# A change to a kernel

A Trainium2 kernel in raw Bass. Each change is traced through the code before it is run; then its result is given, and at the end why.

## The inputs

From the reference program:

~~~python
kernel_name = 'mk_gnn_resnorm_d4_gnn_r8_1c951b'
~~~

The reference program's inputs, by name, type and shape:

~~~text
x: float32 [12500, 32]
src: int32 [400000]
dst: int32 [400000]
edge_attr_3: float32 [400000, 3]
edge_weight: float32 [400000]
L0_gnn_W: float32 [32, 32]
L0_gnn_b: float32 [32]
L1_gnn_w: float32 [4, 32, 32]
L1_gnn_fc_w: float32 [1, 64]
L1_gnn_fc_b: float32 [1]
L1_gnn_bias: float32 [32]
L3_gnn_w1: float32 [1, 64]
L3_gnn_b1: float32 [64]
L3_gnn_w2: float32 [64, 384]
L3_gnn_b2: float32 [384]
~~~

## The kernel

This version passes the check below. Parts that the changes do not touch are left out, as marked.

~~~python
from contextlib import ExitStack, contextmanager
from math import pi, sqrt
import concourse.bass as bass
from concourse import mybir
F32 = mybir.dt.float32
I32 = mybir.dt.int32
U16 = mybir.dt.uint16
BF16 = mybir.dt.bfloat16
ALU = mybir.AluOpType
ACT = mybir.ActivationFunctionType
AX = mybir.AxisListType
P = 128
NODES = 12500
EDGES = 400000
F = 32
HEADS = 4
HIDDEN = 64
RADIAL = 384
BINS = -(-NODES // P)
LAST = NODES - (BINS - 1) * P
COLS = EDGES // P
PER = 4
GROUP = P * PER
SLOTS = 4
PIECES = {"by_dst": 2, "by_src": 1}
# ... lines 26 to 28 left out
TURNS = {name: turns_for(pieces) for name, pieces in PIECES.items()}
HALVES, PIECE, COLUMNS = PIECES["by_dst"], GROUP // PIECES["by_dst"], PER // PIECES["by_dst"]
TABLE = P * -(-max(TURNS[n] * SLOTS * PIECES[n] for n in PIECES) // P)
# ... lines 32 to 44 stand in the diff
@contextmanager
def stage(nc, k):
    made = []
    def sem(name):
        made.append(nc.alloc_semaphore(name))
        return made[-1]
    k.sem = sem
# ... lines 52 to 55 left out
SRC_DEEP = 8
SRC_PASSES = TURNS["by_src"] * SLOTS // SRC_DEEP
# ... lines 58 to 61 left out
        self.engine, self.semaphore, self.n = engine, semaphore, 0
    def restart(self):
        self.engine.sem_clear(self.semaphore)
        self.n = 0
    def step(self, instruction):
        instruction.then_inc(self.semaphore, 1)
        self.n += 1
        return self.n
    def wait(self, n=None):
        self.engine.wait_ge(self.semaphore, self.n if n is None else n)
def spread(ap, axis, n):
    ap = ap.unsqueeze(axis)
    shape = list(ap.shape)
    shape[axis] = n
    return ap.broadcast_to(shape)
def loop(engine, first, end):
    return engine.bass.Fori(first, end, engines=[engine.engine], head_slot={engine.engine: 0})
# ... lines 79 to 85 left out
def node_rows(table):
    whole = table[0:(BINS - 1) * P, :].rearrange("(b p) f -> p b f", p=P)
    return whole, table[(BINS - 1) * P:NODES, :]
def setup(nc, k):
    with stage(nc, k) as ctx:
        made = k.sem("constants_made")
        cleared = k.sem("constants_cleared")
        padded = k.sem("last_bin_cleared")
        loaded = k.sem("setup_loaded")
        block = ctx.enter_context(nc.Block())
# ... lines 96 to 112 left out
        def _(dve):
            dve.memset(k.x[:, BINS - 1, :], 0.0).then_inc(padded, 1)
            dve.wait_ge(made, 6)
            dve.tensor_scalar(k.half_less[:], k.iota[:], -1.0, 0.5, ALU.mult, ALU.add).then_inc(padded, 1)
            dve.wait_ge(padded, 2)
        @block.sync
        def _(sp):
# ... lines 120 to 133 left out
            sp.dma_start(k.w3[HIDDEN:HIDDEN + 1, :],
                         k.in_b3b.rearrange("(a r) -> a r", a=1)).then_inc(loaded, 16)
            sp.wait_ge(loaded, 16 * 13)
def pack_edges(nc, k, q):
    CHUNKS = 5
    CHUNK = COLS // CHUNKS
    with stage(nc, k) as ctx:
        attr = ctx.enter_context(nc.sbuf_tensor("attr", [P, CHUNK, 3], F32))
# ... lines 142 to 148 stand in the diff
        in_order = ctx.enter_context(nc.psum_tensor("order_flags", [P, 512], F32))
        chunk_loaded = k.sem("chunk_loaded")
        src_loaded, dst_loaded, next_loaded = (k.sem(n) for n in ("src_loaded", "dst_loaded", "next_loaded"))
# ... lines 152 to 155 left out
        bins_ready, counted, counts_found = (k.sem(n) for n in ("bins_ready", "counted", "counts_found"))
        summed, order_found, order_summed = (k.sem(n) for n in ("summed", "order_found", "order_summed"))
        table_made, table_stored, table_loaded = (k.sem(n) for n in ("table_made", "table_stored", "table_loaded"))
        own, count_steps = k.sem("pack_steps"), k.sem("count_steps")
        tail_made = k.sem("tail_made")
        tail_stored = k.sem("tail_stored")
        block = ctx.enter_context(nc.Block())
# ... lines 163 to 166 left out
        def _(sp):
            sp.dma_start(k.place_i[:], dst_in).then_inc(dst_loaded, 16)
            sp.dma_start(key[:], k.in_src.rearrange("(p t) -> p t", p=P)).then_inc(src_loaded, 16)
            sp.wait_ge(next_cleared, 1)
            sp.dma_start(next_key[0:P - 1, :], dst_in[1:P, 0:1], allow_slow_non_contiguous=True).then_inc(next_loaded, 16)
            for c in range(CHUNKS):
                if c:
# ... lines 174 to 185 stand in the diff
            pool.memset(next_key[:], 1 << 20).then_inc(next_cleared, 1)
# ... lines 187 to 192 stand in the diff
            for c in range(CHUNKS):
                act.wait_ge(squares_summed, c + 1)
                act.activation(norm[:, 1, :], norm[:, 0, :], ACT.Sqrt).then_inc(root_taken, 1)
                count_bins(act, k, q, count_steps, (BINS + 1) * c // CHUNKS, (BINS + 1) * (c + 1) // CHUNKS)
            act.sem_inc(counted, 1)
        @block.tensor
        def _(pe):
            pe.wait_ge(order_found, 1)
            pe.matmul(in_order[:, 0:1], k.ones[:], ends[:, 3:4], start=True, stop=True).then_inc(order_summed, 1)
            pe.wait_ge(counts_found, 1)
            sum_counts(pe, k, q, sums, summed)
# ... lines 204 to 253 left out
    def sb(n, shape, dt=F32):
        return ctx.enter_context(nc.sbuf_tensor(f"{name}_{n}", shape, dt))
# ... lines 256 to 258 left out
    q.count, q.total, q.start, q.first = (sb(n, [P, BINS]) for n in ("count", "total", "start", "first"))
# ... lines 260 to 263 left out
    q.entry = sb("entry_made", [P, 3, TCOLS], I32)
# ... lines 265 to 271 left out
def count_bins(act, k, q, steps, first=0, end=BINS + 1):
# ... lines 273 to 349 left out
def keep_places(dve, s, q):
    s.wait()
    s.step(dve.copy_predicated(q.place[:], q.mine[:], q.running[:]))
def place_bin(dve, s, k, q, b):
    mark_bin(dve, s, q, k.iota[:, bass.ds(b, 1)])
# ... lines 355 to 376 stand in the diff
ROUNDS = COLS // RUN
def scatter_memory(nc, k, ctx, width, name):
    m = Memory()
    m.index = [ctx.enter_context(nc.sbuf_tensor(f"{name}_index{s}", [P, HALF[s]], I32)) for s in range(2)]
    m.row = [ctx.enter_context(nc.sbuf_tensor(f"{name}_row{s}", [P, HALF[s], width], F32)) for s in range(2)]
    m.staged = [k.sem(f"{name}_staged{s}") for s in range(2)]
    m.written = [k.sem(f"{name}_written{s}") for s in range(2)]
    return m
def stage_rows(sp, k, m, rows):
    def fetch(i, s):
        at = i * RUN + AT[s]
# ... lines 388 to 395 left out
def write_rows(pool, m, table):
    with loop(pool, 0, ROUNDS):
        for s in range(2):
            pool.wait_ge(m.staged[s], 32)
            pool.sem_clear(m.staged[s])
            for j in range(HALF[s]):
                pool.indirect_dma_start(
                    table, bass.IndirectOffsetOnAxis(ap=m.index[s][:, j:j + 1], axis=0),
                    m.row[s][:, j, :], None).then_inc(m.written[s], 16)
    for s in range(2):
        pool.wait_ge(m.written[s], 16 * HALF[s] * ROUNDS)
def order_by_dst(nc, k, q):
    with stage(nc, k) as ctx:
# ... lines 409 to 415 stand in the diff
        @block.sync
        def _(sp):
# ... lines 418 to 433 stand in the diff
            with dve.If(in_order(dve)):
                dve.nop()
            with dve.Else():
                s.step(dve.memset(q.place[:], 0.0))
                s.wait()
                with loop(dve, 0, BINS) as b:
                    place_bin(dve, s, k, q, b)
                s.restart()
# ... lines 442 to 458 stand in the diff
        @block.tensor
        def _(pe):
            tensor(pe)
        @block.scalar
        def _(act):
            scalar(act)
def values(nc, engine, row, first, n, most):
    return nc.values_load_multi_w_load_instructions(
        row[:, bass.ds(first, n)], engines=[engine], min_val=0, max_val=most,
        skip_runtime_bounds_check_because="the table is made within these bounds")[1]
def load_pieces(nc, sp, k, i, s, rows, loaded):
    at = values(nc, mybir.EngineType.SP, k.entry["by_dst"][0:1, 0, :], (i * SLOTS + s) * HALVES, HALVES, EDGES)
# ... lines 471 to 475 left out
DEEP = 8
PASSES = TURNS["by_dst"] * SLOTS // DEEP
# ... lines 478 to 482 left out
def all_turns(engine, one_turn):
    one_turn(0, False)
    with loop(engine, 1, PASSES) as i:
        one_turn(i, True)
# ... lines 487 to 492 left out
def group_columns(i, s):
    return bass.ds((i * DEEP + s) * PER, PER)
def weighted_sum(nc, k, table, q):
    width = F + 1
    with stage(nc, k) as ctx:
        def sb(n, shape, dt):
            return [ctx.enter_context(nc.sbuf_tensor(f"weighted_{n}{s}", shape, dt)) for s in range(DEEP)]
        def sem(n):
            return [k.sem(f"weighted_{n}{s}") for s in range(DEEP)]
        rows = sb("rows", [P, PER, BY_DST], F32)
        far = sb("far", [P, PER, F], F32)
# ... lines 504 to 508 left out
        extra = ctx.enter_context(nc.psum_tensor("weighted_extra", [P, 512], F32))
        iota = extra[:, 0:P]
        sums = extra[:, P:3 * P].rearrange("p (c n) -> p c n", c=2)
        rows_in = sem("rows_in")
        gathered = sem("gathered")
        hot_ready = sem("hot_ready")
# ... lines 515 to 520 stand in the diff
                "table_stored", "table_loaded", "count_steps", "sort_steps"))
        ones_set, spots_loaded = k.sem("weighted_ones_set"), k.sem("weighted_spots_loaded")
        spots = ctx.enter_context(nc.sbuf_tensor("weighted_spots", [1, TABLE], I32))
        own = k.sem("weighted_vector_steps")
        zeroed = k.sem("weighted_zeroed")
        iota_set = k.sem("weighted_iota_set")
        copied = k.sem("weighted_copied")
        begun = k.sem("weighted_begun")
        closed = k.sem("weighted_closed")
        block = ctx.enter_context(nc.Block())
# ... lines 531 to 542 stand in the diff
                    if again:
                        sp.wait_ge(added[s], i)
                    for h in range(HALVES):
                        sp.dma_start(rows[s][:, h * COLUMNS:(h + 1) * COLUMNS, :],
                                     k.edges_by_dst[bass.ds(at[s * HALVES + h], PIECE), :].rearrange(
                                         "(p j) w -> p j w", p=P)).then_inc(rows_in[s], 16)
                    if again and s == DEEP // 2:
# ... lines 550 to 556 stand in the diff
                pool.sem_clear(begun)
                for s in range(DEEP):
                    pool.wait_ge(rows_in[s], (i + 1) * (16 * HALVES))
                    pool.sem_inc(begun, 1)
# ... lines 561 to 566 left out
        def _(dve):
# ... lines 568 to 591 left out
            def one_turn(i, again, place=None):
                for s in range(DEEP):
                    select(i, s, again)
                    if place is not None:
                        at, step = place * RANKS + s // SLOTS, s % SLOTS
                        if step == 0:
                            mark_bin(dve, sort, q, iota[:, bass.ds(at, 1)])
                        elif step == 1:
                            rank_bin(dve, sort, iota[:, 1:2], q, q.first[:, bass.ds(at, 1)])
# ... lines 601 to 606 stand in the diff
            sort.restart()
            dve.wait_ge(counted, 1)
            find_counts(dve, sort, q)
            dve.sem_inc(counts_found, 1)
            dve.wait_ge(summed, 1)
            make_table(dve, sort, k, q, sums, "by_src")
# ... lines 613 to 623 stand in the diff
                            total[:, 0:BINS // PER_BANK, 0:PER_BANK * width]).then_inc(copied, 1)
            dve.tensor_copy(k.sums[:, full * width:],
                            total[:, BINS // PER_BANK, 0:(BINS - full) * width]).then_inc(copied, 1)
            dve.wait_ge(copied, 2)
        @block.tensor
        def _(pe):
            pe.wait_ge(zeroed, 1)
            open_sums(pe, total, zeros)
            def one_turn(i):
# ... lines 633 to 690 left out
def hop_sum(nc, k, table):
    name = f"hop_{k.hops}"
    k.hops += 1
    with stage(nc, k) as ctx:
        def sb(n, shape, dt):
            return [ctx.enter_context(nc.sbuf_tensor(f"{name}_{n}{s}", shape, dt)) for s in range(DEEP)]
        def sem(n):
            return [k.sem(f"{name}_{n}{s}") for s in range(DEEP)]
        index = sb("index", [P, PER], I32)
        far = sb("far", [P, PER, F], F32)
# ... lines 701 to 703 left out
        iota = ctx.enter_context(nc.psum_tensor(f"{name}_iota", [P, 512], F32))[:, 0:P]
        index_ready, gathered, hot_ready, added = (sem(n) for n in ("index_ready", "gathered", "hot_ready", "added"))
        zeroed = k.sem(f"{name}_zeroed")
        iota_set = k.sem(f"{name}_iota_set")
        copied = k.sem(f"{name}_copied")
        begun = k.sem(f"{name}_begun")
        closed = k.sem(f"{name}_closed")
        block = ctx.enter_context(nc.Block())
        @block.scalar
        def _(act):
            def one_turn(i, again):
                for s in range(DEEP):
                    if again:
                        act.wait_ge(added[s], i)
                    act.copy(index[s][:], k.source[:, group_columns(i, s)]).then_inc(index_ready[s], 1)
            all_turns(act, one_turn)
# ... lines 720 to 736 left out
            def one_turn(i, again):
                for s in range(DEEP):
                    if again:
                        dve.wait_ge(added[s], i)
                    dve.tensor_tensor(hot[s][:], spread(iota, 1, PER), spread(k.local[:, group_columns(i, s)], 2, P),
                                      ALU.is_equal).then_inc(hot_ready[s], 1)
# ... lines 743 to 749 left out
        def _(pe):
            pe.wait_ge(zeroed, 1)
            open_sums(pe, total, zeros)
            with loop(pe, 0, PASSES) as i:
                at = values(nc, mybir.EngineType.PE, k.entry["by_dst"][0:1, 1, :], i * (DEEP * HALVES),
                            DEEP * HALVES, BINS - 1)
                for s in range(DEEP):
                    pe.wait_ge(hot_ready[s], i + 1)
                    pe.wait_ge(gathered[s], (i + 1) * (16 * PER))
                    for j in range(PER):
                        last = pe.matmul(total[:].rearrange("p n c -> p (n c)")[
                                             :, bass.ds(at[s * HALVES + j // COLUMNS] * F, F)],
# ... lines 762 to 767 stand in the diff
    staged = ctx.enter_context(nc.sbuf_tensor(f"{name}_staged", [P, BATCH, depth], F32))
    turned = ctx.enter_context(nc.sbuf_tensor(f"{name}_turned", [depth, BATCH, P], F32))
    turned_ps = ctx.enter_context(nc.psum_tensor(f"{name}_turned_ps", [P, 8 * P], F32))
    out = ctx.enter_context(nc.psum_tensor(f"{name}_out", [P, 512], F32))
    rows_staged, rows_turned, copied, multiplied = sem("rows_staged"), sem("rows_turned"), sem("copied"), sem("multiplied")
    own = sem("steps")
# ... lines 774 to 803 left out
        block = ctx.enter_context(nc.Block())
        @block.vector
        def _(dve):
            vector(dve)
        @block.tensor
        def _(pe):
            tensor(pe)
        @block.scalar
        def _(act):
            scalar(act)
def normalize_parts(nc, k, ctx, name, before=None, after=None):
# ... lines 815 to 818 left out
    own = k.sem(f"{name}_steps")
    variance_ready = k.sem(f"{name}_variance_ready")
    deviation_ready = k.sem(f"{name}_deviation_ready")
    ready = k.sem(f"{name}_rows_ready")
# ... lines 823 to 848 left out
def normalize(nc, k, name, before=None, after=None, store=()):
    with stage(nc, k) as ctx:
        vector, scalar, ready = normalize_parts(nc, k, ctx, name, before, after)
        stored = k.sem(f"{name}_rows_stored")
        block = ctx.enter_context(nc.Block())
        @block.vector
        def _(dve):
            vector(dve)
        @block.scalar
        def _(act):
            scalar(act)
        @block.sync
        def _(sp):
            sp.wait_ge(ready, 1)
            for n, (table, rows) in enumerate(store):
                whole, last = node_rows(table)
                sp.dma_start(whole, rows[:, 0:BINS - 1, :]).then_inc(stored, 16)
                sp.dma_start(last, rows[0:LAST, BINS - 1, :]).then_inc(stored, 16)
            if store:
                sp.wait_ge(stored, 32 * len(store))
def first_update_parts(nc, k, ctx):
# ... lines 870 to 894 left out
    def scores_finish(dve, s, i, out):
        s.step(dve.tensor_scalar(k.own_score[:, bass.ds(i * BATCH, BATCH), :], out[:, :, 0:HEADS],
                                 k.fcb[:], None, ALU.add))
        s.step(dve.tensor_copy(k.far_rows[:, bass.ds(i * BATCH, BATCH), F + 1:F + 1 + HEADS],
# ... lines 899 to 910 stand in the diff
        scores[1](pe)
        bound[1](pe)
    def scalar(act):
# ... lines 914 to 924 stand in the diff
    extreme = ctx.enter_context(nc.sbuf_tensor("extreme", [2 * HEADS, 1], F32))
    width = ctx.enter_context(nc.sbuf_tensor("score_width", [P, HEADS + 1], F32))
    reach = ctx.enter_context(nc.sbuf_tensor("score_reach", [P, BINS, HEADS], F32))
    turned = ctx.enter_context(nc.psum_tensor("extremes_turned", [P, 512], F32))
    overall = ctx.enter_context(nc.psum_tensor("extremes_overall", [P, 512], F32))
    own, found, in_rows, reduced, shared = (k.sem(n) for n in (
# ... lines 931 to 964 left out
def attend(nc, k):
    W = F + 1
    def turn(i, slot, of):
        return i * (SRC_DEEP // of) + slot // of + 1
    with stage(nc, k) as ctx:
        def sb(n, shape, dt, count):
# ... lines 971 to 977 stand in the diff
        node_terms = sb("node_terms", [P, 2 * HEADS], F32, 2)
        rescale = sb("rescale", [P, HEADS], F32, 2)
        scaled = ctx.enter_context(nc.sbuf_tensor("att_scaled", [P, HEADS, W], F32))
        masked_ps = ctx.enter_context(nc.psum_tensor("att_masked_ps", [P, HEADS, PER * P], F32))
# ... lines 982 to 988 stand in the diff
        maximum_taken = sem("maximum_taken", 1)[0]
        hot_in_psum, hot_copied = sem("hot_in_psum", 2), sem("hot_copied", 2)
        terms_ready, terms_spread = sem("terms_ready", 2), sem("terms_spread", 2)
        terms_read = sem("terms_read", 1)[0]
# ... lines 993 to 999 stand in the diff
        b_score = sb("b_score", [P, 2, PER, HEADS], F32, SLOTS)
# ... lines 1001 to 1003 left out
        hot_turned, local, score, share, message = (
# ... lines 1005 to 1011 left out
        block = ctx.enter_context(nc.Block())
# ... lines 1013 to 1039 stand in the diff
            dve.memset(k.maximum[:], -BIG).then_inc(cleared, 1)
            dve.wait_ge(cleared, 2)
            for c in range(2):
                dve.sem_inc(part_free[c], 1)
# ... lines 1044 to 1051 stand in the diff
                own_steps.step(dve.tensor_tensor(hot[c][:], spread(k.iota[:], 1, PER),
# ... lines 1053 to 1059 stand in the diff
                dve.tensor_tensor(masked[c][:], spread(absent[c][:], 2, HEADS),
                                  spread(far[s][:, :, W:W + HEADS], 3, P), ALU.add).then_inc(masked_ready[c], 1)
# ... lines 1062 to 1210 left out
        def bounded_vector(dve):
            steps = Steps(dve, own)
            step, wait = steps.step, steps.wait
            step(dve.memset(k.attention[:], 0.0))
            wait()
# ... lines 1216 to 1228 stand in the diff
                                              far[s % SRC_DEEP][:, :, W:W + HEADS], ALU.add))
# ... lines 1230 to 1280 left out
            def one_turn(i, first, last):
                steps.restart()
                at = [None, None, None, *bins(0, SRC_DEEP - 3)] if first else bins(i * SRC_DEEP - 3, SRC_DEEP)
                for s in range(SRC_DEEP):
                    one_group(i, s, groups=min(s + 1, SLOTS) if first else SLOTS, at=at[s])
                wait()
# ... lines 1287 to 1325 left out
            def one_turn(i, first, last):
                at = [None, *bins(0, SRC_DEEP - 1)] if first else bins(i * SRC_DEEP - 1, SRC_DEEP)
                for s in range(SRC_DEEP):
                    if not (first and s < 1):
                        spread_terms(i, s - 1, at[s])
                    turn_hot(i, s)
                    if not (first and s < 2):
                        sum_nodes(i, s - 2)
# ... lines 1334 to 1339 left out
        def bounded_scalar(act):
# ... lines 1341 to 1348 left out
            def one_turn(i, first, last):
                for s in range(SRC_DEEP):
                    copy_hot(i, s)
                    if not (first and s < 1):
                        exponents(i, s - 1)
# ... lines 1354 to 1356 left out
            return engine.value_load(k.bounded[0:1, 0:1], min_val=0, max_val=1) == 1
# ... lines 1358 to 1366 stand in the diff
                bounded_vector(dve)
            with dve.Else():
                general_vector(dve)
        @block.tensor
        def _(pe):
            with pe.If(bounded(pe)):
                bounded_tensor(pe)
            with pe.Else():
                general_tensor(pe)
        @block.scalar
        def _(act):
            with act.If(bounded(act)):
                bounded_scalar(act)
            with act.Else():
                general_scalar(act)
def attention_update(nc, k):
    W = F + 1
# ... lines 1384 to 1401 left out
        block = ctx.enter_context(nc.Block())
        @block.vector
        def _(dve):
            dve.tensor_scalar(k.degree[:], k.degree[:], 1.0, None, ALU.add).then_inc(degree_ready, 1)
            dve.wait_ge(root_ready, 1)
            dve.reciprocal(k.inverse[:], k.degree_root[:]).then_inc(inverse_ready, 1)
            dve.wait_ge(inverse_ready, 1)
        @block.scalar
        def _(act):
            act.wait_ge(degree_ready, 1)
            act.activation(k.degree_root[:], k.degree[:], ACT.Sqrt).then_inc(root_ready, 1)
# ... lines 1413 to 1419 left out
        own, ready, stored = (k.sem(n) for n in ("hop_steps", "hop_rows_ready", "hop_rows_stored"))
        block = ctx.enter_context(nc.Block())
        @block.vector
        def _(dve):
            s = Steps(dve, own)
            s.step(dve.tensor_tensor(k.hop_rows[:], k.hop_rows[:], sums, ALU.add))
            for _ in range(2):
                s.wait()
                s.step(dve.tensor_tensor(k.hop_rows[:], k.hop_rows[:], spread(k.inverse[:], 2, F), ALU.mult))
            s.wait()
            dve.sem_inc(ready, 1)
        @block.sync
        def _(sp):
            sp.wait_ge(ready, 1)
            whole, last = node_rows(k.hop_dram[1])
            sp.dma_start(whole, k.hop_rows[:, 0:BINS - 1, :]).then_inc(stored, 16)
            sp.dma_start(last, k.hop_rows[0:LAST, BINS - 1, :]).then_inc(stored, 16)
            sp.wait_ge(stored, 32)
# ... lines 1438 to 1460 left out
    same = flat / sqrt(3.0)
# ... lines 1462 to 1465 left out
        own = k.sem("radial_steps")
        block = ctx.enter_context(nc.Block())
# ... lines 1468 to 1491 left out
        def sb(n, shape, count):
            return [ctx.enter_context(nc.sbuf_tensor(f"conv_{n}{s}", shape, F32)) for s in range(count)]
        def sem(n, count):
            return [k.sem(f"conv_{n}{s}") for s in range(count)]
        rows = sb("rows", [P, PER, BY_DST], SLOTS)
        far = sb("far", [P, PER, CONV], SLOTS)
# ... lines 1498 to 1502 left out
        turned = [sb(f"turned_{n}", [P, PER, 3, MUL], 2) for n in range(3)]
# ... lines 1504 to 1512 left out
        rows_in, rows_free = sem("rows_in", SLOTS), sem("rows_free", SLOTS)
        gathered, far_free = sem("gathered", SLOTS), sem("far_free", SLOTS)
# ... lines 1515 to 1521 left out
        own, copied, ones_set = (sem(n, 1)[0] for n in ("vector_steps", "scalar_steps", "ones_set"))
        block = ctx.enter_context(nc.Block())
        entry, first_node = k.entry["by_dst"], k.first_node["by_dst"]
# ... lines 1525 to 1648 left out
            def one_turn(i, first, last):
                for s in range(SLOTS):
                    if not (last and s == SLOTS - 1):
                        radial(i, s + 1)
                    if not (first and s == 0):
                        sum_nodes(i, s - 1)
# ... lines 1655 to 1749 left out
            def one_turn(i, first, last):
                steps.restart()
                for s in range(SLOTS):
                    one_group(i, s, before=not (first and s == 0), added=not (first and s < 2))
                wait()
# ... lines 1755 to 1775 left out
def gnn_kernel(nc, x, src, dst, edge_attr_3, edge_weight, L0_gnn_W, L0_gnn_b, L1_gnn_w, L1_gnn_fc_w,
               L1_gnn_fc_b, L1_gnn_bias, L3_gnn_w1, L3_gnn_b1, L3_gnn_w2, L3_gnn_b2, out):
    k = Memory()
    k.in_x, k.in_src, k.in_dst, k.in_attr, k.in_weight = x, src, dst, edge_attr_3, edge_weight
# ... lines 1780 to 1783 left out
    k.hops = 0
# ... lines 1785 to 1793 stand in the diff
    k.node_dram = dram("first_nodes", [TABLE], F32)
    with ExitStack() as ctx:
        def sb(name, shape, dt=F32):
            return ctx.enter_context(nc.sbuf_tensor(name, shape, dt))
        k.iota, k.ident, k.before, k.ones = (sb(n, [P, P]) for n in ("iota", "ident", "before", "ones"))
# ... lines 1799 to 1809 left out
        k.entry = {n: sb(f"entry_{n}", [1, 2, LISTED[n]], I32) for n in ("by_dst",)}
        k.first_node = {n: sb(f"first_node_{n}", [P, LISTED[n]]) for n in ("by_dst",)}
# ... lines 1812 to 1815 left out
        k.update = sb("update", [P, BATCH, F])
        setup(nc, k)
        k.place_i = ctx.enter_context(nc.sbuf_tensor("place_i", [P, COLS], I32))
        with ExitStack() as sorting:
            k.rows = sorting.enter_context(nc.sbuf_tensor("rows_by_dst", [P, COLS, BY_DST], F32))
# ... lines 1821 to 1825 left out
        k.source = sb("source_of_edge", [P, PASSES * DEEP * PER], I32)
        k.local = sb("local_of_edge", [P, PASSES * DEEP * PER])
        with nc.sbuf_tensor("sums_first", [P, BINS * (F + 1)], F32) as k.sums, \
                nc.sbuf_tensor("far_rows_sb", [P, BINS, FAR], F32) as k.far_rows:
            with ExitStack() as sorting:
                by_src = sort_memory(nc, sorting, "src")
# ... lines 1832 to 1840 stand in the diff
                    nc.sbuf_tensor("share", [P, BATCH, HEADS], F32) as k.share:
                attend(nc, k)
                attention_update(nc, k)
            with nc.sbuf_tensor("sums", [P, BINS * (F + 1)], F32) as k.sums:
# ... lines 1845 to 1869 left out
~~~

## The check

Each version is built for the chip and then run in the instruction-level simulator with its race detector on. The run must end, and the outputs must be finite and agree with the reference within bounds. A version can fail by a data race, a semaphore race, a deadlock, NaN or inf, wrong values, a read of memory that it has not written, or a refusal by the build. The simulator fills memory that was never written with NaN and refuses most reads of bytes that still belong to an earlier tile. The race detector takes semaphore waits and drains, with what follows from them, as order. Queue order serves between TensorE's matmuls and transposes, except in the row-tile case below; on another engine it does not order a compute instruction's write after an earlier compute instruction's read, whatever the distance. It also counts as data races, when nothing orders them, two engines on one PSUM bank and 32-partition quadrant, reads included; two matmuls from different row tiles of one tiling mode into one bank and quadrant; and two Pool instructions in which different Q7 cores both read or both write the same 16 partitions, the cores being counted from each operand's start partition. A wait on an engine's compute instruction covers its earlier compute instructions. Most reads of SBUF or PSUM bytes last written under another tensor's name are refused, padding included.

## Change 1, to the kernel above

~~~diff
--- before.py
+++ after.py
@@ -32,13 +32,14 @@
 TCOLS = TABLE // P
 LISTED = {n: P * -(-(TURNS[n] * SLOTS * PIECES[n]) // P) for n in PIECES}
 BY_DST = 8
-BY_SRC = 2
 FAR = 40
+SRC_AT = F + 1 + HEADS
+TRASH = EDGES + GROUP
 BIG = 1e30
 EPS = 1e-5
 BATCH = 7
 MUL = 8
-RANGE = 50.0
+RANGE = -1.0
 AHEAD = 2
 BLOCK = 2 * MUL
 CONV = MUL + 5 * BLOCK
@@ -142,7 +143,7 @@
         weight = ctx.enter_context(nc.sbuf_tensor("weight_chunk", [P, CHUNK], F32))
         norm = ctx.enter_context(nc.sbuf_tensor("attr_norm", [P, 2, CHUNK], F32))
         key = ctx.enter_context(nc.sbuf_tensor("edge_key", [P, COLS], I32))
-        tail = ctx.enter_context(nc.sbuf_tensor("tail", [P, PER, BY_DST], F32))
+        tail = ctx.enter_context(nc.sbuf_tensor("tail", [P, PER, FAR], F32))
         ends = ctx.enter_context(nc.sbuf_tensor("edge_ends", [P, 4], F32))
         next_key = ctx.enter_context(nc.sbuf_tensor("next_key", [P, 1], I32))
         sums = ctx.enter_context(nc.psum_tensor("dst_sums", [P, 2, 512], F32))
@@ -174,12 +175,14 @@
                     sp.wait_ge(chunk_packed, c)
                 sp.dma_start(attr[:], attr_in[:, c * CHUNK:(c + 1) * CHUNK, :]).then_inc(chunk_loaded, 16)
                 sp.dma_start(weight[:], weight_in[:, c * CHUNK:(c + 1) * CHUNK]).then_inc(chunk_loaded, 16)
-            sp.wait_ge(tail_made, 2)
+            sp.wait_ge(tail_made, 3)
             sp.dma_start(k.edges_by_dst[EDGES:EDGES + GROUP, :].rearrange("(p j) w -> p j w", p=P),
+                         tail[:, :, 0:BY_DST]).then_inc(tail_stored, 16)
+            sp.dma_start(k.rows_by_src[EDGES:EDGES + GROUP, :].rearrange("(p j) w -> p j w", p=P),
                          tail[:]).then_inc(tail_stored, 16)
-            sp.dma_start(k.edges_by_src[EDGES:EDGES + GROUP, :].rearrange("(p j) w -> p j w", p=P),
-                         tail[:, :, 0:BY_SRC]).then_inc(tail_stored, 16)
-            sp.wait_ge(tail_stored, 32)
+            sp.dma_start(k.place_dram[EDGES:EDGES + GROUP].rearrange("(p j) -> p j", p=P),
+                         tail[:, :, 0], allow_slow_non_contiguous=True).then_inc(tail_stored, 16)
+            sp.wait_ge(tail_stored, 48)
             move_table(sp, k, q, "by_dst", table_made, table_stored, table_loaded)
         @block.gpsimd
         def _(pool):
@@ -187,6 +190,7 @@
             pool.memset(tail[:], 0.0).then_inc(tail_made, 1)
             pool.wait_ge(tail_made, 1)
             pool.memset(tail[:, :, 1], -1.0).then_inc(tail_made, 1)
+            pool.memset(tail[:, :, SRC_AT], -1.0).then_inc(tail_made, 1)
         @block.scalar
         def _(act):
             act.wait_ge(bins_ready, 1)
@@ -355,22 +359,6 @@
     rank_bin(dve, s, k.ones[:, 0:1], q, q.first[:, bass.ds(b, 1)])
     keep_places(dve, s, q)
     s.wait()
-def pack_ends(nc, k, rows):
-    with stage(nc, k) as ctx:
-        keys = [ctx.enter_context(nc.sbuf_tensor(f"ends{n}", [P, COLS], I32)) for n in range(2)]
-        loaded = k.sem("ends_loaded")
-        packed = k.sem("ends_packed")
-        block = ctx.enter_context(nc.Block())
-        @block.sync
-        def _(sp):
-            sp.dma_start(keys[0][:], k.in_dst.rearrange("(p t) -> p t", p=P)).then_inc(loaded, 16)
-            sp.dma_start(keys[1][:], k.in_src.rearrange("(p t) -> p t", p=P)).then_inc(loaded, 16)
-        @block.vector
-        def _(dve):
-            dve.wait_ge(loaded, 32)
-            dve.tensor_copy(rows[:, :, 0].bitcast(I32), keys[0][:]).then_inc(packed, 1)
-            dve.tensor_copy(rows[:, :, 1], keys[1][:]).then_inc(packed, 1)
-            dve.wait_ge(packed, 2)
 RUN = 25
 HALF = [13, 12]
 AT = [0, 13]
@@ -409,7 +397,8 @@
         q.place = ctx.enter_context(nc.sbuf_tensor("dst_place", [P, COLS], F32))
         q.running = ctx.enter_context(nc.sbuf_tensor("dst_running", [P, COLS], F32))
         m = scatter_memory(nc, k, ctx, BY_DST, "dst")
-        own, places_ready, copied = k.sem("dst_place_steps"), k.sem("dst_places_ready"), k.sem("dst_rows_copied")
+        own, places_ready, copied, written = (k.sem(f"dst_{n}") for n in (
+            "place_steps", "places_ready", "rows_copied", "rows_written"))
         block = ctx.enter_context(nc.Block())
         def in_order(engine):
             return engine.value_load(k.in_order[0:1, 0:1], min_val=0, max_val=1) == 1
@@ -418,16 +407,24 @@
             with sp.If(in_order(sp)):
                 sp.dma_start(k.edges_by_dst[0:EDGES, :].rearrange("(p t) w -> p t w", p=P),
                              k.rows[:]).then_inc(copied, 16)
-                sp.wait_ge(copied, 16)
+                sp.dma_start(k.src_dram.rearrange("(p t) -> p t", p=P),
+                             k.in_src.rearrange("(p t) -> p t", p=P)).then_inc(copied, 16)
+                sp.wait_ge(copied, 32)
             with sp.Else():
                 sp.wait_ge(places_ready, 1)
                 stage_rows(sp, k, m, k.rows)
+                sp.wait_ge(written, 1)
+                sp.dma_start(k.src_dram.rearrange("(p t) -> p t", p=P),
+                             k.edges_by_dst[0:EDGES, 0].bitcast(I32).rearrange("(p t) -> p t", p=P),
+                             allow_slow_non_contiguous=True).then_inc(copied, 16)
+                sp.wait_ge(copied, 16)
         @block.gpsimd
         def _(pool):
             with pool.If(in_order(pool)):
                 pool.nop()
             with pool.Else():
                 write_rows(pool, m, k.edges_by_dst)
+                pool.sem_inc(written, 1)
         @block.vector
         def _(dve):
             s = Steps(dve, own)
@@ -442,17 +439,10 @@
                 s.step(dve.tensor_copy(k.place_i[:], q.place[:]))
                 s.wait()
                 dve.sem_inc(places_ready, 1)
-def order_by_src(nc, k, rows):
+def first_update(nc, k):
     with stage(nc, k) as ctx:
-        m = scatter_memory(nc, k, ctx, BY_SRC, "src")
         vector, tensor, scalar = first_update_parts(nc, k, ctx)
         block = ctx.enter_context(nc.Block())
-        @block.sync
-        def _(sp):
-            stage_rows(sp, k, m, rows)
-        @block.gpsimd
-        def _(pool):
-            write_rows(pool, m, k.edges_by_src)
         @block.vector
         def _(dve):
             vector(dve)
@@ -515,6 +505,8 @@
         message_ready = sem("message_ready")
         added = sem("added")
         weight_kept, weight_saved = k.sem("weighted_weight_kept"), k.sem("weighted_weight_saved")
+        local_kept, local_saved = k.sem("weighted_local_kept"), k.sem("weighted_local_saved")
+        places_ready, places_saved = k.sem("weighted_places_ready"), k.sem("weighted_places_saved")
         src_loaded, bins_ready, counted, counts_found, summed, table_made, table_stored, table_loaded, \
             count_steps, sort_steps = (k.sem(f"sort_src_{n}") for n in (
                 "loaded", "bins_ready", "counted", "counts_found", "summed", "table_made",
@@ -531,12 +523,16 @@
         entry, first_node = k.entry["by_dst"], k.first_node["by_dst"]
         @block.sync
         def _(sp):
-            sp.dma_start(k.place_i[:], k.in_src.rearrange("(p t) -> p t", p=P)).then_inc(src_loaded, 16)
+            sp.dma_start(k.place_i[:], k.src_dram.rearrange("(p t) -> p t", p=P)).then_inc(src_loaded, 16)
             sp.dma_start(spots[:], k.entry_dram[2:3, :]).then_inc(spots_loaded, 16)
             def save(i):
                 sp.wait_ge(weight_kept, (i + 1) * DEEP)
                 sp.dma_start(k.weight_by_group[bass.ds(i * DEEP, DEEP), :].rearrange("g (p j) -> p g j", p=P),
                              weight[:]).then_inc(weight_saved, 16)
+                sp.wait_ge(local_kept, i + 1)
+                sp.dma_start(k.local_dram[bass.ds(i * DEEP, DEEP), :].rearrange("g (p j) -> p g j", p=P),
+                             k.local[:, bass.ds(i * (DEEP * PER), DEEP * PER)].rearrange(
+                                 "p (g j) -> p g j", j=PER)).then_inc(local_saved, 16)
             def one_turn(i, again):
                 at = values(nc, mybir.EngineType.SP, entry[0:1, 0, :], i * (DEEP * HALVES), DEEP * HALVES, EDGES)
                 for s in range(DEEP):
@@ -550,7 +546,11 @@
                         save(i - 1)
             all_turns(sp, one_turn)
             save(PASSES - 1)
+            sp.wait_ge(places_ready, 1)
+            sp.dma_start(k.place_dram[0:EDGES].rearrange("(p t) -> p t", p=P), q.place[:]).then_inc(places_saved, 16)
             sp.wait_ge(weight_saved, 16 * PASSES)
+            sp.wait_ge(local_saved, 16 * PASSES)
+            sp.wait_ge(places_saved, 16)
         @block.gpsimd
         def _(pool):
             with loop(pool, 0, PASSES) as i:
@@ -601,6 +601,7 @@
                         elif step == SLOTS - 1:
                             keep_places(dve, sort, q)
                             sort.wait()
+                dve.sem_inc(local_kept, 1)
             one_turn(0, False)
             with loop(dve, 1, RANKING) as i:
                 one_turn(i, True)
@@ -613,11 +614,9 @@
             dve.sem_inc(table_made, 1)
             with loop(dve, RANKING, RANKING + BINS // RANKS) as i:
                 one_turn(i, True, place=i - RANKING)
-            sort.restart()
-            sort.step(dve.tensor_copy(k.place_i[:], q.place[:]))
+            dve.sem_inc(places_ready, 1)
             with loop(dve, RANKING + BINS // RANKS, PASSES) as i:
                 one_turn(i, True)
-            sort.wait()
             dve.wait_ge(closed, 7)
             full = (BINS // PER_BANK) * PER_BANK
             dve.tensor_copy(k.sums[:, 0:full * width].rearrange("p (b n) -> p b n", n=PER_BANK * width),
@@ -762,6 +761,129 @@
                                          hot[s][:, j, :], far[s][:, j, :], start=False, stop=False)
                     last.then_inc(added[s], 1)
             close_sums(pe, total, zeros, closed)
+def push_rows(nc, k):
+    with stage(nc, k) as ctx:
+        def sb(n, shape, count, dt=F32):
+            return [ctx.enter_context(nc.sbuf_tensor(f"push_{n}{s}", shape, dt)) for s in range(count)]
+        def sem(n, count):
+            return [k.sem(f"push_{n}{s}") for s in range(count)]
+        def nth(i, s):
+            return i * (DEEP // SLOTS) + s // SLOTS
+        place = sb("place", [P, PER], DEEP)
+        moved = sb("moved", [P, PER], DEEP)
+        index = sb("index", [P, PER], DEEP, I32)
+        row = sb("row", [P, PER, FAR], DEEP)
+        line = sb("line", [P, GROUP], SLOTS)
+        turned = sb("turned", [P, P, PER], SLOTS)
+        off_centre = sb("off_centre", [P, PASSES * DEEP * PER], 1)[0]
+        trash, node = sb("trash", [P, PER], 1)[0], sb("node", [P, 1], 1)[0]
+        near = ctx.enter_context(nc.psum_tensor("push_near", [P, SLOTS, 512], F32))
+        node_ps = ctx.enter_context(nc.psum_tensor("push_node", [P, 512], F32))[:, 0:1]
+        place_in, index_ready, row_ready, written = (sem(n, DEEP) for n in (
+            "place_in", "index_ready", "row_ready", "written"))
+        line_in, turned_ready, near_ready, near_copied = (sem(n, SLOTS) for n in (
+            "line_in", "turned_ready", "near_ready", "near_copied"))
+        numbered, cleared, begun, line_begun, own = (sem(n, 1)[0] for n in (
+            "numbered", "cleared", "begun", "line_begun", "vector_steps"))
+        block = ctx.enter_context(nc.Block())
+        entry = k.entry["by_dst"]
+        @block.sync
+        def _(sp):
+            def one_turn(i, again):
+                at = values(nc, mybir.EngineType.SP, entry[0:1, 0, :], i * (DEEP * HALVES), DEEP * HALVES, EDGES)
+                sp.sem_clear(line_begun)
+                for s in range(DEEP):
+                    b = s % SLOTS
+                    if again:
+                        sp.wait_ge(index_ready[s], i)
+                    if again or s >= SLOTS:
+                        sp.wait_ge(turned_ready[b], nth(i, s))
+                        sp.sem_inc(line_begun, 1)
+                    sp.dma_start(line[b][:].unsqueeze(1), k.local_dram[
+                        bass.ds(i * DEEP + s, 1), :].partition_broadcast(P)).then_inc(line_in[b], 16)
+                    for h in range(HALVES):
+                        sp.dma_start(place[s][:, h * COLUMNS:(h + 1) * COLUMNS],
+                                     k.place_dram[bass.ds(at[s * HALVES + h], PIECE)].rearrange(
+                                         "(p j) -> p j", p=P)).then_inc(place_in[s], 16)
+            all_turns(sp, one_turn)
+        @block.gpsimd
+        def _(pool):
+            pool.iota(trash[:], pattern=[[1, PER]], base=TRASH, channel_multiplier=PER,
+                      allow_small_or_imprecise_dtypes=True).then_inc(numbered, 1)
+            pool.iota(node[:], pattern=[[1, 1]], base=0, channel_multiplier=1,
+                      allow_small_or_imprecise_dtypes=True).then_inc(numbered, 1)
+            with loop(pool, 0, PASSES) as i:
+                pool.sem_clear(begun)
+                for s in range(DEEP):
+                    pool.wait_ge(index_ready[s], i + 1)
+                    pool.wait_ge(near_copied[s % SLOTS], nth(i, s) + 1)
+                    pool.wait_ge(row_ready[s], i + 1)
+                    pool.sem_inc(begun, 1)
+                    for j in range(PER):
+                        pool.indirect_dma_start(
+                            k.rows_by_src, bass.IndirectOffsetOnAxis(ap=index[s][:, j:j + 1], axis=0),
+                            row[s][:, j, :], None).then_inc(written[s], 16)
+            for s in range(DEEP):
+                pool.wait_ge(written[s], PASSES * (16 * PER))
+        @block.vector
+        def _(dve):
+            steps = Steps(dve, own)
+            for s in range(DEEP):
+                dve.memset(row[s][:], 0.0).then_inc(cleared, 1)
+            dve.wait_ge(numbered, 2)
+            steps.step(dve.tensor_copy(node_ps, node[:]))
+            steps.step(dve.tensor_scalar(off_centre[:], k.local[:], (P - 1) / 2, None, ALU.subtract))
+            steps.wait()
+            steps.step(dve.tensor_tensor(off_centre[:], off_centre[:], off_centre[:], ALU.mult))
+            steps.wait()
+            def one_turn(i, again):
+                steps.restart()
+                for s in range(DEEP):
+                    b = s % SLOTS
+                    dve.wait_ge(place_in[s], (i + 1) * (16 * HALVES))
+                    n_moved = steps.step(dve.tensor_tensor(place[s][:], place[s][:], trash[:], ALU.subtract))
+                    dve.wait_ge(line_in[b], (nth(i, s) + 1) * 16)
+                    if again or s >= SLOTS:
+                        dve.wait_ge(near_ready[b], nth(i, s))
+                    dve.tensor_tensor(turned[b][:].rearrange("n p j -> n (p j)"), line[b][:],
+                                      node_ps.broadcast_to([P, GROUP]), ALU.is_equal).then_inc(turned_ready[b], 1)
+                    steps.wait(n_moved)
+                    n_moved = steps.step(dve.scalar_tensor_tensor(
+                        moved[s][:], off_centre[:, group_columns(i, s)], (P / 2) ** 2, place[s][:], ALU.is_lt, ALU.mult))
+                    if again:
+                        dve.wait_ge(written[s], i * (16 * PER))
+                    steps.wait(n_moved)
+                    dve.tensor_tensor(index[s][:], moved[s][:], trash[:], ALU.add).then_inc(index_ready[s], 1)
+            all_turns(dve, one_turn)
+        @block.tensor
+        def _(pe):
+            def one_turn(i, again):
+                at = values(nc, mybir.EngineType.PE, entry[0:1, 1, :], i * (DEEP * HALVES), DEEP * HALVES, BINS - 1)
+                for s in range(DEEP):
+                    b = s % SLOTS
+                    pe.wait_ge(turned_ready[b], nth(i, s) + 1)
+                    if again or s >= SLOTS:
+                        pe.wait_ge(near_copied[b], nth(i, s))
+                    for j in range(PER):
+                        last = pe.matmul(near[:, b, j * FAR:(j + 1) * FAR], turned[b][:, :, j],
+                                         k.far_rows[:].rearrange("p b w -> p (b w)")[
+                                             :, bass.ds(at[s * HALVES + j // COLUMNS] * FAR, FAR)],
+                                         start=True, stop=True)
+                    last.then_inc(near_ready[b], 1)
+            all_turns(pe, one_turn)
+        @block.scalar
+        def _(act):
+            act.wait_ge(cleared, DEEP)
+            def one_turn(i, again):
+                for s in range(DEEP):
+                    b = s % SLOTS
+                    if again:
+                        act.wait_ge(written[s], i * (16 * PER))
+                    act.copy(row[s][:, :, SRC_AT], k.source[:, group_columns(i, s)]).then_inc(row_ready[s], 1)
+                    act.wait_ge(near_ready[b], nth(i, s) + 1)
+                    act.copy(row[s][:, :, 0:SRC_AT], near[:, b, 0:PER * FAR].rearrange("p (j w) -> p j w", w=FAR)[
+                        :, :, 0:SRC_AT]).then_inc(near_copied[b], 1)
+            all_turns(act, one_turn)
 def project_parts(nc, k, ctx, name, source, depth, weights, width, finish):
     def sem(n):
         return k.sem(f"{name}_{n}")
@@ -899,12 +1021,10 @@
                                out[:, :, HEADS:2 * HEADS]))
     scores = project_parts(nc, k, ctx, "scores", scores_source, F, k.scorer[:], 2 * HEADS, scores_finish)
     bound = bound_parts(nc, k, ctx)
-    ready, stored = k.sem("far_rows_ready"), k.sem("far_rows_stored")
     def vector(dve):
         dense[0](dve)
         norm[0](dve)
         scores[0](dve)
-        dve.sem_inc(ready, 1)
         bound[0](dve)
     def tensor(pe):
         dense[1](pe)
@@ -914,11 +1034,6 @@
         dense[2](act)
         norm[1](act)
         scores[2](act)
-        act.wait_ge(ready, 1)
-        whole, last = node_rows(k.far_dram)
-        act.dma_start(whole, k.far_rows[:, 0:BINS - 1, :]).then_inc(stored, 16)
-        act.dma_start(last, k.far_rows[0:LAST, BINS - 1, :]).then_inc(stored, 16)
-        act.wait_ge(stored, 32)
     return vector, tensor, scalar
 def bound_parts(nc, k, ctx):
     extremes = ctx.enter_context(nc.sbuf_tensor("extremes", [P, 2 * HEADS], F32))
@@ -971,7 +1086,6 @@
             return [ctx.enter_context(nc.sbuf_tensor(f"att_{n}{s}", shape, dt)) for s in range(count)]
         def sem(n, count):
             return [k.sem(f"att_{n}{s}") for s in range(count)]
-        rows = sb("rows", [P, PER, BY_SRC], F32, SRC_DEEP)
         far = sb("far", [P, PER, FAR], F32, SRC_DEEP)
         masked = sb("masked", [P, PER, HEADS, P], F32, 2)
         top = sb("top", [P, 4, HEADS], F32, 2)
@@ -982,7 +1096,6 @@
         hot_ps = ctx.enter_context(nc.psum_tensor("att_hot_ps", [P, PER * P], F32))
         terms_ps = ctx.enter_context(nc.psum_tensor("att_terms_ps", [P, PER, P], F32))
         part = [ctx.enter_context(nc.psum_tensor(f"att_part{s}", [P, 512], F32)) for s in range(2)]
-        rows_in, rows_free = sem("rows_in", SRC_DEEP), sem("rows_free", SRC_DEEP)
         gathered, far_free = sem("gathered", SRC_DEEP), sem("far_free", SRC_DEEP)
         hot_ready, absent_ready = sem("hot_ready", 2), sem("absent_ready", 2)
         masked_ready, masked_turned = sem("masked_ready", 2), sem("masked_turned", 2)
@@ -993,7 +1106,7 @@
         score_ready, share_ready = sem("score_ready", 2), sem("share_ready", 2)
         message_ready, part_ready, part_free = sem("message_ready", 2), sem("part_ready", 2), sem("part_free", 2)
         own = sem("vector_steps", 1)[0]
-        cleared, begun = sem("cleared", 1)[0], sem("begun", 1)[0]
+        cleared = sem("cleared", 1)[0]
         b_hot = sb("b_hot", [P, PER, P], F32, SLOTS)
         b_local = sb("b_local", [P, PER], F32, SLOTS)
         b_turned = sb("b_turned", [P, PER * P], F32, SLOTS)
@@ -1013,27 +1126,13 @@
         entry, first_node = k.entry["by_src"], k.first_node["by_src"]
         def load_rows(sp):
             for s in range(SRC_DEEP):
-                sp.sem_inc(rows_free[s], 1)
+                sp.sem_inc(far_free[s], 1)
             with loop(sp, 0, SRC_PASSES) as i:
                 at = values(nc, mybir.EngineType.SP, entry[0:1, 0, :], i * SRC_DEEP, SRC_DEEP, EDGES)
                 for s in range(SRC_DEEP):
-                    sp.wait_ge(rows_free[s], i + 1)
-                    sp.dma_start(rows[s][:], k.edges_by_src[bass.ds(at[s], GROUP), :].rearrange(
-                        "(p j) w -> p j w", p=P)).then_inc(rows_in[s], 16)
-        def gather_far(pool):
-            for s in range(SRC_DEEP):
-                pool.sem_inc(far_free[s], 1)
-            with loop(pool, 0, SRC_PASSES) as i:
-                pool.sem_clear(begun)
-                for s in range(SRC_DEEP):
-                    pool.wait_ge(rows_in[s], (i + 1) * 16)
-                    pool.wait_ge(far_free[s], i + 1)
-                    pool.sem_inc(begun, 1)
-                    for j in range(PER):
-                        pool.indirect_dma_start(
-                            far[s][:, j, :], None, k.far_dram,
-                            bass.IndirectOffsetOnAxis(ap=rows[s][:, j, 0:1].bitcast(I32), axis=0)
-                        ).then_inc(gathered[s], 16)
+                    sp.wait_ge(far_free[s], i + 1)
+                    sp.dma_start(far[s][:], k.rows_by_src[bass.ds(at[s], GROUP), :].rearrange(
+                        "(p j) w -> p j w", p=P)).then_inc(gathered[s], 16)
         def general_vector(dve):
             own_steps = Steps(dve, own)
             dve.memset(k.attention[:], 0.0).then_inc(cleared, 1)
@@ -1044,8 +1143,8 @@
             def select(i, s):
                 c = s % 2
                 own_steps.restart()
-                dve.wait_ge(gathered[s], (i + 1) * (16 * PER))
-                own_steps.step(dve.tensor_scalar(local[c][:], rows[s][:, :, 1],
+                dve.wait_ge(gathered[s], (i + 1) * 16)
+                own_steps.step(dve.tensor_scalar(local[c][:], far[s][:, :, SRC_AT],
                                                  first_node[:, bass.ds(i * SRC_DEEP + s, 1)], None,
                                                  ALU.subtract))
                 own_steps.wait()
@@ -1053,7 +1152,6 @@
                                                  spread(local[c][:], 2, P), ALU.is_equal))
                 own_steps.wait()
                 dve.sem_inc(hot_ready[c], 1)
-                dve.sem_inc(rows_free[s], 1)
             def mask(i, s):
                 c = s % 2
                 dve.wait_ge(absent_ready[c], turn(i, s, 2))
@@ -1216,13 +1314,12 @@
             for c in range(2):
                 dve.sem_inc(part_free[c], 1)
             def local_node(i, s):
-                dve.wait_ge(gathered[s], (i + 1) * (16 * PER))
-                return step(dve.tensor_scalar(b_local[s % SLOTS][:], rows[s][:, :, 1],
+                dve.wait_ge(gathered[s], (i + 1) * 16)
+                return step(dve.tensor_scalar(b_local[s % SLOTS][:], far[s][:, :, SRC_AT],
                                               first_node[:, bass.ds(i * SRC_DEEP + s, 1)], None, ALU.subtract))
             def one_hot(s):
                 dve.tensor_tensor(b_hot[s % SLOTS][:], spread(k.iota[:], 1, PER),
                                   spread(b_local[s % SLOTS][:], 2, P), ALU.is_equal).then_inc(b_hot_ready[s % SLOTS], 1)
-                dve.sem_inc(rows_free[s], 1)
             def raw_score(i, s):
                 dve.wait_ge(b_terms_spread[s % SLOTS], turn(i, s, SLOTS))
                 return step(dve.tensor_tensor(b_score[s % SLOTS][:, 0], b_terms[s % 2][:, :, 0:HEADS],
@@ -1358,9 +1455,6 @@
         @block.sync
         def _(sp):
             load_rows(sp)
-        @block.gpsimd
-        def _(pool):
-            gather_far(pool)
         @block.vector
         def _(dve):
             with dve.If(bounded(dve)):
@@ -1785,9 +1879,11 @@
     def dram(name, shape, dt):
         return nc.dram_tensor(name, shape, dt).ap()
     k.edges_by_dst = dram("edges_by_dst", [EDGES + GROUP, BY_DST], F32)
-    k.edges_by_src = dram("edges_by_src", [EDGES + GROUP, BY_SRC], F32)
+    k.rows_by_src = dram("rows_by_src", [TRASH + GROUP, FAR], F32)
+    k.src_dram = dram("src_by_dst", [EDGES], I32)
+    k.place_dram = dram("place_by_dst", [EDGES + GROUP], F32)
+    k.local_dram = dram("local_by_group", [PASSES * DEEP, GROUP], F32)
     k.weight_by_group = dram("weight_by_group", [TURNS["by_dst"] * SLOTS, GROUP], F32)
-    k.far_dram = dram("far_rows", [NODES, FAR], F32)
     k.conv_dram = dram("conv_rows", [NODES, CONV], F32)
     k.hop_dram = [dram(f"hop_rows{n}", [NODES, F], F32) for n in range(2)]
     k.entry_dram = dram("entries", [3, TABLE], I32)
@@ -1832,9 +1928,8 @@
                 by_src.place = sorting.enter_context(nc.sbuf_tensor("src_place", [P, COLS], F32))
                 by_src.running = sorting.enter_context(nc.sbuf_tensor("src_running", [P, COLS], F32))
                 weighted_sum(nc, k, k.in_x, by_src)
-            with nc.sbuf_tensor("rows_by_src", [P, COLS, BY_SRC], F32) as rows:
-                pack_ends(nc, k, rows)
-                order_by_src(nc, k, rows)
+            first_update(nc, k)
+            push_rows(nc, k)
         with nc.sbuf_tensor("hop_rows", [P, BINS, F], F32) as k.hop_rows:
             with nc.sbuf_tensor("attention", [P, BINS * HEADS * (F + 1)], F32) as k.attention, \
                     nc.sbuf_tensor("denominator", [P, BATCH, HEADS], F32) as k.denominator, \
~~~

### Trace

1. Hunks in order.
- Constants: `BY_SRC` goes; `SRC_AT` = 32+1+4 = 37, `TRASH` = 400512; `RANGE` 50.0 becomes -1.0.
- `tail` widens to [128,4,40].
- `pack_edges` SP: `tail_made` wait 3; three stores, `tail_stored` 48.
- `pack_edges` Pool: third memset, `tail[:, :, SRC_AT]`.
- `pack_ends` removed.
- `order_by_dst`: semaphore `written`; `src_dram` filled in both branches.
- `order_by_src` becomes `first_update`, no scatter.
- `weighted_sum`: four new semaphores; `place_i` loaded from `src_dram`; saves of `k.local` and `q.place`; `local_kept` increment; `places_ready` replaces the copy to `place_i`.
- `push_rows` new: SBUF rings, PSUM `near` (4 banks), `node_ps` (1 bank), scatter to `rows_by_src`.
- `first_update_parts`: `far_dram` store and `ready` removed.
- `attend`: `rows`, `gather_far` removed; SP loads `far`; `gathered` counts 16.
- DRAM tensors and call order.

2. Tail. Pool writes column 1 and column 37 after `pool.wait_ge(tail_made, 1)`; the bytes are disjoint, and both operands start at partition 0, so each core keeps its 16 partitions. `tail_made` reaches 3 only after all three memsets; 3×16 = 48 matches. `place_dram` tail receives 0.0.

3. `order_by_dst`. In-order branch: two DMAs on `copied`, one wait at the full 32. Else branch: `write_rows` ends with waits on `m.written[s]`, then `pool.sem_inc(written, 1)`, and SP waits before reading `edges_by_dst`. The strided copy has 400000 one-element runs over 16 engines, 25000 each, under the 65,535 limit in the Trainium skill, "DMA: Bandwidth & Descriptors".

4. `local_kept`. DVE increments at the end of each `one_turn` by `sem_inc`, a sequencer instruction. Does it cover the write of `k.local`? `select` is left out. SP also waits `added[s]` ≥ i for s up to 4 before `save(i-1)`, and `weight_kept` ≥ (i+1)·8, whose producer is left out. Not decidable from print. One increment per pass gives PASSES in total, matching the last `save(PASSES - 1)`. SP does not increment in step with DVE, but DVE's turn i needs `rows_in` for s = 5..7, issued after `save(i-1)`; so `local_kept` cannot pass i before that wait.

5. `places_ready`. The last `keep_places` is followed by `sort.wait()`, then `sem_inc`. SP's read of `q.place` is ordered; the removed trailing `sort.wait()` guarded only the removed copy.

6. `push_rows`, `line` and `turned`. nth(i,s) = 2i + s//4. SP overwrites `line[b]` after `turned_ready[b]` ≥ nth: i=0,s=4 waits 1, the is_equal of s=0. DVE overwrites `turned[b]` after `near_ready[b]` ≥ nth, incremented by the last matmul. PE overwrites `near[:, b]` after `near_copied[b]` ≥ nth. Each slot is 512 fp32, one bank, so ACT on bank b and PE on bank b+1 are apart. `node_ps` is touched by DVE only. Four matmuls with `start=True` into disjoint 40-column ranges clear bits, not data; nothing accumulates.

7. `place[s]`. SP reloads after `index_ready[s]` ≥ i, which follows `steps.wait(n_moved)` covering both the in-place subtract and the read into `moved`. DVE waits (i+1)·32: both halves, no later load in flight. `moved[s]` rewritten in pass i: the earlier read is the add that raised `index_ready[s]`; SP waited on it, then DMA, then `place_in`; ordered by chain.

8. `index[s]`, `row[s]`. DVE and ACT both wait `written[s]` ≥ 64i before rewriting. Pool's next scatters need `index_ready` i+1, which follows that wait, so 64i is met only by earlier passes. Pool waits `near_copied[b]` ≥ nth+1: for i=0,s=0 the value 1. ACT may run ahead to s=4 and raise it to 2 before Pool waits, since `row[4]` is another buffer; the wait is monotone with one producer, a pattern that remains ordered. Columns 38, 39 come from the memset, ordered by `cleared` through ACT. `act.copy` converts I32 `k.source` to fp32, as attend needs.

9. `steps.restart()`. At each turn start the last counted step was waited by `steps.wait(n_moved)`; the clear follows. Before turn 0 `steps.wait()` precedes. `line_begun` and `begun` are cleared and raised by one engine, never waited.

10. Bytes the matmul reads. The moving operand is `k.far_rows[...][:, bass.ds(at*FAR, FAR)]`, 40 columns of one bin. `far_rows_sb` is [128,98,40]. The printed writer, `scores_finish`, fills columns 33:37; columns 0:33 come from left-out lines. Who writes 37, 38, 39? No printed line. The passing version stored `k.far_rows[:, 0:BINS - 1, :]` at full width by DMA, and the check refuses reads of foreign bytes, padding included; so those columns were written under this name, for bins 0..96 and rows 0:84 of bin 97 (LAST = 12500 − 12416 = 84). Reads beyond that store's: partitions 84..127 of bin 97, all 40 columns. `scores_finish` covers 14 batches of 7 bins on all partitions; whole-tile writes cover that bin, and a memset is left out. If those rows held NaN, 0×NaN would spread; `k.x` pad rows are zeroed in `setup`, and normalisation has `EPS`. No printed fault.

11. Scatter indices. Valid when (local − 63.5)² < 4096, local in 0..127; index = place. Otherwise `moved` = 0 and index = `trash` = 400512 + 4p + j, at most 401023 < 401024 rows. Values are below 2^24, exact. Within one DMA the indices are unique. But every group writes the same trash rows: slot s column j and slot s+1 column j both write row 400512+4p+j where partition p is invalid in both. Pool waits nothing on `written[s]` before issuing slot s+1. Are both invalid at once? A piece holds 256 edges; a bin averages 4082 edges, so about one piece in 16 is partial, with high partitions invalid. Neighbouring bins' partial groups lie about 8 groups apart, within the ring of 8; group g+d with d<8 is unordered against g, and d ≥ 8 is ordered through DVE's `written` wait. Padding entries at the table's end give several consecutive wholly invalid groups if pointed at foreign rows, as the −1 tail suggests. Those DMAs write identical DRAM rows with nothing between; the same skill page states that queue order does not order DMAs. Valid rows are disjoint, as in `write_rows`; trash rows are not. This is a write-write race.

12. Layout. `local_dram` group row is "(p j)", `turned` is "n (p j)", consistent; `place` halves follow the `rows` layout.

13. `attend`. SP waits `far_free[s]` ≥ i+1, primed by SP; `far[..., SRC_AT]` is read early on DVE, before the left-out release. `RANGE` = −1 forces `general_*`, a deliberate path test meant to give right values; its body is left out.

14. Forecast. No build refusal or deadlock shows in print; the builder's handling of `partition_broadcast` is not decidable. The fault that follows from printed lines is the unordered repeated scatter into trash rows of `rows_by_src`; the version is expected to fail by a data race in `push_rows`.

Verdict before the run: it fails with a data race (chance of passing: 42 in 100).

### Result

The version failed with a data race.

~~~text
RaceCondition: Single-core race (core 0)
WRITE(rows_by_src) without proper synchronization with prior op WRITE(rows_by_src) that updates push_written0 to 3600, but this WRITE only waited on push_written0 >= 3584 since its last clear or decrement (104 increments before that are not counted). Both are SDMA packets (numbered per (queue, engine) ring, over the whole run, in the order their producers registered them): prior is packet #5120 on SWDGE queue 0 (qPoolDynamic) engine 15; current is packet #5148 on SWDGE queue 0 (qPoolDynamic) engine 15: same ring (engine 15), but no packet from #5120 up to (not including) #5148 carries DMB or W [cut]
Prior Instruction I-3365 :  PL DMACopy out=[dt.float32@rows_by_src_set:[[40, 401024], [1, 40]]] in=[dt.float32@push_row0_set:[[160, 128], [1, 40]], dt.int32@push_index0_set:[[4, 128], [1, 1]], R[Pool_last_index_3363]] queue=qPoolDynamic mode=Copy oob_is_err=True cce_op=AluOpType.bypass single_packet=False ant_dge_precooked=False  update:S[push_written0]+=16
Current Instruction I-3479 :  PL DMACopy out=[dt.float32@rows_by_src_set:[[40, 401024], [1, 40]]] in=[dt.float32@push_row7_set:[[160, 128], [1, 40]], dt.int32@push_index7_set:[[4, 128], [1, 1]], R[Pool_last_index_3477]] queue=qPoolDynamic mode=Copy oob_is_err=True cce_op=AluOpType.bypass single_packet=False ant_dge_precooked=False  update:S[push_written7]+=16
~~~

## Trying a fix

Step 11 found it: both writes go to `rows_by_src`, the prior one counted by `push_written0` (to 3600, waited only to 3584 = 56·64), the current one from slot 7. The message is cut after "DMB or W". Each of the eight slots needs its own trash rows.

~~~diff
--- before.py
+++ after.py
@@ -777,5 +777,5 @@
         turned = sb("turned", [P, P, PER], SLOTS)
         off_centre = sb("off_centre", [P, PASSES * DEEP * PER], 1)[0]
-        trash, node = sb("trash", [P, PER], 1)[0], sb("node", [P, 1], 1)[0]
+        trash, node = sb("trash", [P, DEEP * PER], 1)[0], sb("node", [P, 1], 1)[0]
         near = ctx.enter_context(nc.psum_tensor("push_near", [P, SLOTS, 512], F32))
         node_ps = ctx.enter_context(nc.psum_tensor("push_node", [P, 512], F32))[:, 0:1]
@@ -809,5 +809,5 @@
         @block.gpsimd
         def _(pool):
-            pool.iota(trash[:], pattern=[[1, PER]], base=TRASH, channel_multiplier=PER,
+            pool.iota(trash[:], pattern=[[1, DEEP * PER]], base=TRASH, channel_multiplier=DEEP * PER,
                       allow_small_or_imprecise_dtypes=True).then_inc(numbered, 1)
             pool.iota(node[:], pattern=[[1, 1]], base=0, channel_multiplier=1,
@@ -842,5 +842,6 @@
                     b = s % SLOTS
                     dve.wait_ge(place_in[s], (i + 1) * (16 * HALVES))
-                    n_moved = steps.step(dve.tensor_tensor(place[s][:], place[s][:], trash[:], ALU.subtract))
+                    n_moved = steps.step(dve.tensor_tensor(place[s][:], place[s][:],
+                                                           trash[:, s * PER:(s + 1) * PER], ALU.subtract))
                     dve.wait_ge(line_in[b], (nth(i, s) + 1) * 16)
                     if again or s >= SLOTS:
@@ -854,5 +855,6 @@
                         dve.wait_ge(written[s], i * (16 * PER))
                     steps.wait(n_moved)
-                    dve.tensor_tensor(index[s][:], moved[s][:], trash[:], ALU.add).then_inc(index_ready[s], 1)
+                    dve.tensor_tensor(index[s][:], moved[s][:], trash[:, s * PER:(s + 1) * PER],
+                                      ALU.add).then_inc(index_ready[s], 1)
             all_turns(dve, one_turn)
         @block.tensor
@@ -1880,5 +1882,5 @@
         return nc.dram_tensor(name, shape, dt).ap()
     k.edges_by_dst = dram("edges_by_dst", [EDGES + GROUP, BY_DST], F32)
-    k.rows_by_src = dram("rows_by_src", [TRASH + GROUP, FAR], F32)
+    k.rows_by_src = dram("rows_by_src", [TRASH + DEEP * GROUP, FAR], F32)
     k.src_dram = dram("src_by_dst", [EDGES], I32)
     k.place_dram = dram("place_by_dst", [EDGES + GROUP], F32)
~~~

Row TRASH + 32p + 4s + j differs for every slot, partition and column, up to 404607 in a table of 404608 rows. A slot's next pass waits `written[s]` before its index is made. `trash` grows by 112 bytes a partition, and all sums stay exact below 2^24. The remaining risk lies in later stages that the race hid: the last bin's rows 84 to 127 in the matmul, and the `general_*` path that `RANGE` selects. Chance of passing: 77 in 100.

The patched version passed the check.

The run confirms that separate dump rows close the race, and the last bin and `general_*` pass too (the patched version was not run on a chip). It cures the overlap without a wait, for 3,584 more DRAM rows. "Each of the eight slots needs its own trash rows": a Pool wait on the other slots' `written` would also order them. The matmul of "later stages" stands in `push_rows` itself. No other shared dump row is printed.

## Why change 1 failed

The rule comes from the Trainium skill, "DMA: Bandwidth & Descriptors": sharing a queue and engine does not order two DMAs' writes; the completion semaphore does. The passing kernel's `write_rows` scatters equally unordered, protected, as far as the print shows, by each edge having its own place.

By the code only the checker objects: `attend` loads 512 rows from offsets bounded by `EDGES`, so it stays below `TRASH`, and the contested rows are not read (chip not run).

The trace in hindsight. Step 11 decided it. Step 4 has one slip beside the fault: `save(i - 1)` waits for `weight_kept` ≥ i·8, and (i+1)·8 belongs to `save(i)`. Step 11 has a loose phrase too: groups "about 8 groups apart" are not all "within the ring of 8", since by its own next clause a distance of 8 or more is ordered. The message pairs slots 0 and 7 of pass 56, groups 448 and 455, which are seven apart and so unordered.

Step 11 rested on left-out table code for which lanes are invalid. Its padding case, "Padding entries at the table's end", was a guess that the message does not confirm; why pass 56 is first is not derivable from the print. Steps 4, 10 and 13 also rested on left-out lines.

The patched version leaves those lines alone and passes, so the doubts on `local_kept`, the 40-column read of `k.far_rows`, `general_*` and `partition_broadcast` close for the build and the simulator only. That `RANGE` = -1 selects `general_*` still rests on left-out lines; the pass alone does not show which branch ran. The trace named no second fault, and the run showed none.

To carry over. When a new indirect scatter sends masked-out lanes to dump rows, check whether DMAs of different ring slots can name the same dump row while in flight together. A wait on one slot's completion semaphore orders that slot's reuse, not the slots issued in between.
